# A change to a kernel

A Trainium2 kernel in raw Bass. Each change is traced through the code before it is run; then its result is given, and at the end why.

## The inputs

From the reference program:

~~~python
kernel_name = 'mk_gnn_preln_d2_gnn_r32_a1e572'
~~~

The reference program's inputs, by name, type and shape:

~~~text
x: float32 [3125, 128]
src: int32 [50000]
dst: int32 [50000]
edge_attr_16: float32 [50000, 16]
L0_gnn_W1: float32 [128, 128]
L0_gnn_b1: float32 [128]
L0_gnn_W2: float32 [128, 128]
L0_gnn_b2: float32 [128]
L1_gnn_weights: float32 [5, 128, 256]
L1_gnn_atts: float32 [5, 2, 256]
L1_gnn_biases: float32 [5, 128]
L1_gnn_edge_ws: float32 [5, 256, 16]
L1_gnn_edge_bs: float32 [5, 256]
~~~

## The kernel

This version passes the check below. Parts that the changes do not touch are left out, as marked.

~~~python
from contextlib import ExitStack
import concourse.bass as bass
from concourse import mybir
ALU = mybir.AluOpType
ACT = mybir.ActivationFunctionType
F32 = mybir.dt.float32
BF16 = mybir.dt.bfloat16
I32 = mybir.dt.int32
AX = mybir.AxisListType.X
P = 128
N = 3125
D = 128
E = 50000
H = 2
LAYERS = 5
FA = 16
NT = -(-N // P)
NP = NT * P
K = 28
TILES = 392
REAL = -(-E // P)
GRP = 4
WIN = 24
ROW = D + H
REG = 3
HF = H * FA
EC = HF + 2 * H
BIG = 1e30
LAST_BASE = NP - WIN
SLOPE = 0.2
LN_EPS = 1e-5
SM_EPS = 1e-16
PC = 28
NPC = TILES // PC
PAD_DST = 8191
CH = [K] * 13 + [16, 11]
NC = len(CH)
TC = [sum(CH[:c]) for c in range(NC + 1)]
GROUPS = [(c, t, min(GRP, TC[c + 1] - t)) for c in range(NC) for t in range(TC[c], TC[c + 1], GRP)]
G = len(GROUPS)
GC = [[g for g in range(G) if GROUPS[g][0] == c] for c in range(NC)]
GROUP_OF = [g for g in range(G) for _ in range(GROUPS[g][2])]
RING = 60
SHIFT = 25
NGATH = 5
NAT = 3
TB = 5
GCN_G = TILES // GRP
GCN_C = TILES // K
DOTS = H * NT
TQ = 4
NQ = -(-NT // TQ)
NDUMP = H * K * FA // D
POOL_MUL = (1, 3, 5)
assert TC[NC] == REAL and RING >= SHIFT + NT
def slot(t):
    return (t + SHIFT) % RING
def s_tile_of(c, i):
    n = 3 * c + i // 2
    return n if c < 9 and i % 2 == 1 and i < 6 and n < NT else None
def pool_group(g):
    return g % (K // GRP) in POOL_MUL
def act_groups(g):
    return sum(not pool_group(k) for k in range(g + 1))
def lag(c):
    return max(0, len(GC[c]) - 4)
def in_class(c, layer):
    per = sum(CH[k] for k in range(c % NGATH, NC, NGATH))
    return layer * per + sum(CH[k] for k in range(c % NGATH, c + 1, NGATH))
def program(nc, x, src_rows, src_key, src_flat, dst_col, dst_next_col, dst_flat, dst_first, dst_before,
            attr, W1, b1, W2, b2,
            weights, weightsT, attT, edge_w, edge_b, edge_woT, biases, edge_bias, out):
    with ExitStack() as ctx:
        def sb(name, shape, dt=F32):
            return ctx.enter_context(nc.sbuf_tensor(name, shape, dt))
        def sem(name):
            return ctx.enter_context(nc.semaphore(name))
        table = nc.dram_tensor("table", (NP, ROW), F32, kind="Internal").ap()
        x_mid = nc.dram_tensor("x_mid", (NP, D), F32, kind="Internal").ap()
        lo_dram = nc.dram_tensor("lo_dram", (P, TILES), BF16, kind="Internal").ap()
        v_dram = nc.dram_tensor("v_dram", (LAYERS * 4, D), F32, kind="Internal").ap()
        table_pj = table.rearrange("(j p) f -> p j f", p=P)
        x_mid_pj = x_mid.rearrange("(j p) f -> p j f", p=P)
        x_pj = x.rearrange("(j p) f -> p j f", p=P)
        acc = sb("acc", [P, REG, NP])
        ai_rows = sb("ai_rows", [P, H, NP])
        ring = sb("ring", [P, RING, ROW])
        onehot = sb("onehot", [P, TILES, WIN])
        S = sb("S", [P, NT, H * D])
        est = sb("est", [P, 2, K, EC])
        at = sb("at", [P, NAT, K, FA])
        ai_win = sb("ai_win", [P, K, H, WIN])
        prod = sb("prod", [P, H * K * FA])
        pw = sb("pw", [P, 3, GRP, H, WIN])
        start_add = sb("start_add", [H * K, NC, P], BF16)
# ... lines 96 to 110 left out
        sel = sb("sel", [1, H, P])
        identf = sb("identf", [P, P])
        ones = sb("ones", [P, P])
        Wl = sb("Wl", [P, 2, H * D + H])
# ... lines 115 to 117 left out
        vrow = sb("vrow", [P, H, D])
        V4 = sb("V4", [P, LAYERS, 4])
        v17 = sb("v17", [P, LAYERS, H, FA + 1])
        node_ai = sb("node_ai", [P, H, NT])
        node_aj = sb("node_aj", [P, H, NT])
        noedge = sb("noedge", [P, NT])
        norm_dst = sb("norm_dst", [P, NT])
        c1 = sb("c1", [P, H, NT])
        c2 = sb("c2", [P, H, NT])
        sc = sb("sc", [P, 4, H, NT])
        hT = sb("hT", [P, 2, P])
        y = sb("y", [P, 2, D])
        stat = sb("stat", [P, 6])
        mv = sb("mv", [P, 4])
        eps = sb("eps", [P, 1])
        xt = ring[:, 0:NT, :]
        xmid = ring[:, NT:2 * NT, 0:D]
        Bl = y[0:EC, :, :].rearrange("p b f -> p (b f)")
        dump = prod[:, :].rearrange("p (b f) -> p b f", f=D)
        accf = acc[:, :, :].rearrange("p r n -> p (r n)")
        aif = ai_rows[:, :, :].rearrange("p r n -> p (r n)")
        rowsf = ring[:, :, :].rearrange("p a b -> p (a b)")
        Sf = S[:, :, :].rearrange("p j f -> p (j f)")
        cut = [0]
        def part(base, n, dt=F32):
            words = n if dt != BF16 else (n + 1) // 2
            v = base[:, cut[0]:cut[0] + words]
            cut[0] += words
            return v if dt == F32 else v.bitcast(dt)[:, 0:n]
        key_i = part(accf, TILES, I32)
        lo_i = part(accf, TILES, I32)
        hi_i = part(accf, TILES, I32)
        flat_i = part(accf, TILES, I32)
        dst_f = part(accf, TILES)
        flag_f = part(accf, TILES)
        row0_i = part(accf, TILES + 1, I32)
        row1_i = part(accf, TILES + 1, I32)
# ... lines 155 to 157 left out
        lof = part(accf, TILES, BF16)
        hi_d = part(accf, TILES, BF16)
        norm_src = part(accf, NT)
        s_deg = part(accf, 4 * NT)
        e_rest = part(accf, PC)
        w1s = part(accf, D)
        h0 = part(accf, D)
        h0T = part(accf, 1)
        h0b = part(accf, P)
        xrow = part(accf, D)
        iota_b = part(accf, P, BF16)
        ewo = part(accf, LAYERS * H * (FA + 1)).rearrange("p (l h k) -> p l h k", l=LAYERS, h=H)
        attTs = part(accf, LAYERS * 4).rearrange("p (l q) -> p l q", l=LAYERS)
        cut[0] = max(cut[0], NP)
        r_e = part(accf, TILES)
        dstc_i = part(accf, TILES, I32)
        dstn_i = part(accf, TILES, I32)
        iota_f = part(accf, WIN)
        n_e = part(accf, TILES)
        s_e = part(accf, TILES)
        s_nd = part(accf, NT)
        n_rest = part(accf, NT)
        b1s = part(accf, D)
        gs = part(accf, D)
        assert cut[0] <= REG * NP
        cut[0] = 0
        oh_lo = part(rowsf, 2 * P * PC, BF16).rearrange("p (b l t) -> p b l t", b=2, l=P)
        oh_hi = part(rowsf, 2 * NT * PC, BF16).rearrange("p (b h t) -> p b h t", b=2, h=NT)
        wparts = part(rowsf, 2 * 4 * NT * PC, BF16).rearrange("p (b q h t) -> p b q h t", b=2, q=4, h=NT)
        parts = part(rowsf, 2 * 4 * PC, BF16).rearrange("p (b q t) -> p b q t", b=2, q=4)
        hi_mask = part(rowsf, NT * PC, BF16).rearrange("p (h t) -> p h t", h=NT)
        n_parts = part(rowsf, 3 * NT, BF16).rearrange("p (q h) -> p q h", q=3)
        s_parts = part(rowsf, 3 * NT, BF16).rearrange("p (q h) -> p q h", q=3)
        assert cut[0] <= RING * ROW
        cut[0] = 0
        pre = part(rowsf, 3 * GRP * D).rearrange("p (b k f) -> p b k f", b=3, k=GRP)
        rows = part(rowsf, 3 * GRP * D).rearrange("p (b k f) -> p b k f", b=3, k=GRP)
        assert cut[0] <= P * PC
        cut[0] = 0
        lob = part(aif, 3 * PC * P, BF16).rearrange("p (b e) -> p b e", b=3)
        picked = part(aif, PC * NT).rearrange("p (t h) -> p t h", t=PC)
        iota_i = part(aif, P, I32)
        iotap_i = part(aif, 1, I32)
        iota_p = part(aif, 1)
        assert cut[0] <= H * NP
        cut[0] = 0
        rcur = part(Sf, NC * P, I32).rearrange("p (c e) -> p c e", e=P)
        rprev = part(Sf, NC * P, I32).rearrange("p (c e) -> p c e", e=P)
        rnext = part(Sf, NC * P, I32).rearrange("p (c e) -> p c e", e=P)
        lo_s = part(Sf, TILES, BF16)
        hi_s = part(Sf, TILES, BF16)
        lo_d = part(Sf, TILES, BF16)
        assert cut[0] <= NT * H * D
        estf = est[:, :, :, :].rearrange("p b k e -> p (b k e)")
        iota_rep = estf[:, 0:P * PC // 2].bitcast(BF16).rearrange("p (l t) -> p l t", l=P)
        w2s = ai_win[:, :, :, :].rearrange("p k h w -> p (k h w)")[:, 0:D]
        b2s = ai_win[:, :, :, :].rearrange("p k h w -> p (k h w)")[:, D:2 * D]
        bank = [ctx.enter_context(nc.psum_tensor(f"bank{i}", [P, 512], F32)) for i in range(8)]
        def grp_sum(g, k):
            return bank[g % 3][:, k * REG * WIN:(k + 1) * REG * WIN]
        loaded = sem("loaded")
        loaded_rows = sem("loaded_rows")
        made = sem("made")
        step = sem("step")
        added = sem("added")
        key_in = sem("key_in")
        flat_in = sem("flat_in")
        row_in = sem("row_in")
        dst_in = sem("dst_in")
        sel_set = sem("sel_set")
# ... lines 228 to 280 left out
        acc_zero = sem("acc_zero")
        win_ready = sem("win_ready")
        win_used = sem("win_used")
        al_ready = sem("al_ready")
        al_ps = sem("al_ps")
        scan1 = sem("scan1")
        row_ps = sem("row_ps")
        scan2 = sem("scan2")
        col_ps = sem("col_ps")
        diff_phi = sem("diff_phi")
        diff_al = sem("diff_al")
        exp_phi = sem("exp_phi")
        exp_al = sem("exp_al")
        t_ps = sem("t_ps")
        phi_ps = sem("phi_ps")
        p_ready = sem("p_ready")
        issued = sem("issued")
        sums = sem("sums")
        nsc_ps = sem("nsc_ps")
        nsc_m = sem("nsc_m")
        nsc_e = sem("nsc_e")
        coef = sem("coef")
        u_sb = sem("u_sb")
        self_sb = sem("self_sb")
        y_ps = sem("y_ps")
        y_sb = sem("y_sb")
        h_sb = sem("h_sb")
        row_done = sem("row_done")
        dotted = sem("dotted")
        aj_read = sem("aj_read")
        ai_ps = sem("ai_ps")
        ai_sb = [sem(f"ai_sb{h}") for h in range(H)]
        wv_sb = sem("wv_sb")
        tr_ps = sem("tr_ps")
        tr_sb = sem("tr_sb")
        s_ps = sem("s_ps")
        s_sb = sem("s_sb")
        out_w = sem("out_w")
        block = ctx.enter_context(nc.Block())
        PRE_LOADS = [(srci[:, :], src_rows),
                     (w1s, W1), (b1s, b1.rearrange("(o d) -> o d", o=1).broadcast_to((P, D))),
                     (w2s, W2), (b2s, b2.rearrange("(o d) -> o d", o=1).broadcast_to((P, D))),
                     (xrow[0:1, :], x[0:1, :]),
                     (WTs.rearrange("p l h f -> p (l h f)"), weightsT),
                     (attTs.rearrange("p l q -> p (l q)"), attT),
                     (ewo.rearrange("p l h k -> p (l h k)"), edge_woT)]
        N_LOADS = 16 * len(PRE_LOADS)
        ROW_BLOCKS = [(0, 13, K), (13, 14, CH[13]), (14, 15, CH[14])]
        @block.sync
        def _(sp):
            sp.dma_start(key_i, src_key).then_inc(key_in, 16)
            sp.dma_start(flat_i, src_flat).then_inc(flat_in, 16)
            sp.dma_start(row0_i[0:1, :], dst_first).then_inc(row_in, 16)
            sp.dma_start(row1_i[0:1, :], dst_before).then_inc(row_in, 16)
            sp.dma_start(dstc_i, dst_col).then_inc(dst_in, 16)
            sp.dma_start(dstn_i, dst_next_col).then_inc(dst_in, 16)
            for dst, s in PRE_LOADS:
                sp.dma_start(dst, s).then_inc(loaded, 16)
            lo_flat = lo_dram.rearrange("(o p) t -> o (p t)", o=1)
            def lo_chunk(n):
                c = n % NPC
                sp.dma_start(lob[:, n % 3, :], lo_flat[:, c * PC * P:(c + 1) * PC * P].broadcast_to((P, PC * P)))\
                    .then_inc(lob_in[n % 3], 16)
            sp.wait_ge(lo_sb, 1)
            sp.dma_start(lo_dram, lof).then_inc(lo_w, 16)
            for hh in range(H):
                for dst, off in ((rcur, 1), (rprev, 0), (rnext, 2)):
                    for ca, cb, k in ROW_BLOCKS:
                        v = dst_flat[0, off + TC[ca] * P:off + TC[cb] * P].rearrange("(c r e) -> r c e", r=k, e=P)
                        sp.dma_start(dst[hh * k:(hh + 1) * k, ca:cb, :], v).then_inc(loaded_rows, 16)
# ... lines 351 to 355 left out
            def node_weights(layer):
                sp.dma_start(Wl[:, layer % 2, 0:H * D], weights[layer * P:(layer + 1) * P, :]).then_inc(lay_w, 16)
                sp.dma_start(ebl[:, :], edge_b[layer:layer + 1, :].broadcast_to((P, H * D))).then_inc(lay_w, 16)
                sp.dma_start(biasl[:, :], biases[layer:layer + 1, :].broadcast_to((P, D))).then_inc(lay_w, 16)
                for h in range(H):
                    q = 4 * layer + 2 * h + 1
                    sp.dma_start(vrow[:, h, :], v_dram[q:q + 1, :].broadcast_to((P, D))).then_inc(lay_w, 16)
            def edge_weights(layer):
                sp.dma_start(El[:, :], edge_w[layer * P:(layer + 1) * P, :]).then_inc(lay_e, 16)
                sp.dma_start(Bl, edge_bias[layer * EC:(layer + 1) * EC, :]).then_inc(lay_e, 16)
            def attr_chunk(gc):
                c = gc % NC
                sp.dma_start(at[:, gc % NAT, 0:CH[c], :].rearrange("p k f -> p (k f)"),
                             attr[:, TC[c] * FA:TC[c + 1] * FA]).then_inc(at_in[gc % NAT], 16)
            sp.wait_ge(vT_sb, 1)
# ... lines 371 to 376 left out
            sp.dma_start(xt[:, :, 0:D], x_pj).then_inc(xt_in, 16)
            sp.wait_ge(x2_ready, 1)
            sp.dma_start(x_mid_pj, xt[:, :, 0:D]).then_inc(xmid_w, 16)
            def table_tiles(layer):
                for j in range(0, NT, TB):
                    sp.wait_ge(dotted, layer * DOTS + H * (j + TB))
                    sp.dma_start(table_pj[:, j:j + TB, :], xt[:, j:j + TB, :]).then_inc(table_w, 16)
            for layer in range(LAYERS):
                table_tiles(layer)
                for c in range(NC):
                    gc = layer * NC + c
                    if gc + NAT < LAYERS * NC:
                        sp.wait_ge(est_ready, gc + 1)
                        attr_chunk(gc + NAT)
                    if c == 2:
                        sp.wait_ge(y_ps, NT * (layer + 1))
                        sp.wait_ge(h_sb, NT * (layer + 1))
                        edge_weights(layer)
                    if c == 9:
                        if layer < LAYERS - 1:
                            sp.wait_ge(s_sb, NT * (layer + 1))
                            sp.wait_ge(dotted, DOTS * (layer + 1))
                            node_weights(layer + 1)
            sp.wait_ge(sums, LAYERS * G)
            sp.wait_ge(xmid_w, 16)
            sp.dma_start(xmid, x_mid_pj).then_inc(xmid_in, 16)
            for j in range(NT):
                n = P if j < NT - 1 else N - (NT - 1) * P
                sp.wait_ge(row_done, j + 1)
                sp.dma_start(out[j * P:j * P + n, :], xt[0:n, j, 0:D]).then_inc(out_w, 16)
            sp.wait_ge(out_w, 16 * NT)
        @block.gpsimd
        def _(pool):
            GP = nc.gpsimd
            GP.iota(iota_i, [[1, P]], base=0, channel_multiplier=0).then_inc(made, 1)
            GP.iota(iotap_i, [[0, 1]], base=0, channel_multiplier=1).then_inc(made, 1)
            GP.memset(ones[:, :], 1.0).then_inc(made, 1)
            GP.memset(identf[:, :], 0.0).then_inc(made, 1)
            pool.wait_ge(made, 4)
            GP.affine_select(out=identf[:, :], in_=identf[:, :], compare_op=ALU.not_equal, fill=1.0,
                             base=0, pattern=[[-1, P]], channel_multiplier=1).then_inc(made, 1)
            GP.memset(sel[:, :, :], 0.0).then_inc(sel_set, 1)
            pool.wait_ge(sel_set, 1)
            for h in range(H):
                GP.memset(sel[:, h, h * FA:(h + 1) * FA], 1.0)
                GP.memset(sel[:, h, HF + h:HF + h + 1], 1.0).then_inc(sel_set, 1)
            for g in range(GCN_G):
                z = pre[:, g % 3, :, :]
                if pool_group(g):
                    ts = slice(g * GRP, (g + 1) * GRP)
                    pool.wait_ge(se_ready, g // (K // GRP) + 1)
                    if g >= 3:
                        pool.wait_ge(rows_done, g - 2)
                    GP.tensor_tensor(z, gs.unsqueeze(1).broadcast_to((P, GRP, D)),
                                     s_e[:, ts].unsqueeze(2).broadcast_to((P, GRP, D)), ALU.mult).then_inc(pool_mul, 1)
                    pool.wait_ge(pool_mul, g + 1 - act_groups(g))
                else:
                    pool.wait_ge(pre_mul, act_groups(g))
                GP.tensor_tensor(z, z, b1s.unsqueeze(1).broadcast_to((P, GRP, D)), ALU.add).then_inc(pre_add, 1)
            def clear_tile(n, j):
                pool.wait_ge(y_ps, n + j + 1)
                nc.gpsimd.memset(acc[:, :, j * P:(j + 1) * P], 0.0).then_inc(acc_zero, 1)
            for j in range(NT):
                clear_tile(0, j)
            for layer in range(LAYERS):
                pool.wait_ge(table_w, 16 * (NT // TB) * (layer + 1))
                for t in range(REAL):
                    if t == RING - SHIFT:
                        pool.wait_ge(aj_read, layer + 1)
                    if RING - SHIFT <= t < RING - SHIFT + NT:
                        pool.wait_ge(tr_ps, NT * layer + t - (RING - SHIFT) + 1)
                    if t >= RING and (t == RING or GROUP_OF[t - RING] != GROUP_OF[t - RING - 1]):
                        pool.wait_ge(sums, layer * G + GROUP_OF[t - RING] + 1)
                    c = GROUPS[GROUP_OF[t]][0]
                    nc.gpsimd.indirect_dma_start(
                        out=ring[:, slot(t), :], out_offset=None, in_=table,
                        in_offset=bass.IndirectOffsetOnAxis(ap=srci[:, t:t + 1], axis=0), engine_sem=issued,
                    ).then_inc(gath[c % NGATH], 16)
                for j in range(NT + 3):
                    if j < NT:
                        pool.wait_ge(u_sb, NT * layer + j + 1)
                        nc.gpsimd.tensor_tensor(S[:, j, 0:D], S[:, j, 0:D], S[:, j, D:2 * D], ALU.add)\
                            .then_inc(self_sb, 1)
                    if j >= 3 and layer < LAYERS - 1:
                        clear_tile(NT * (layer + 1), j - 3)
        def ai_copy(copy, engine, layer, q, h):
            a, b = q * TQ * P, min(NP, (q + 1) * TQ * P)
            engine.wait_ge(ai_ps, H * NQ * layer + H * q + h + 1)
            copy(ai_rows[:, h, a:b], bank[4 + h][:, 0:b - a]).then_inc(ai_sb[h], 1)
# ... lines 466 to 473 left out
            def pre_product(g):
                if pool_group(g):
                    return
                act.wait_ge(se_ready, g // (K // GRP) + 1)
                if g >= 3:
                    act.wait_ge(rows_done, g - 2)
                for k in range(GRP):
                    t = g * GRP + k
                    ins = nc.scalar.activation(pre[:, g % 3, k, :], gs, ACT.Copy, scale=s_e[:, t:t + 1])
                ins.then_inc(pre_mul, 1)
# ... lines 484 to 515 left out
            def exps(layer, c):
                gc, hk = layer * NC + c, H * CH[c]
                act.wait_ge(diff_phi, gc + 1)
                nc.scalar.activation(phi[:, 1, :], phi[:, 0, :], ACT.Exp).then_inc(exp_phi, 1)
                act.wait_ge(diff_al, gc + 1)
                nc.scalar.activation(bwd[0:hk, :], bwd[0:hk, :], ACT.Exp).then_inc(exp_al, 1)
            def self_scale(layer, j):
                for h in range(H):
                    ins = nc.scalar.activation(S[:, j, h * D:(h + 1) * D], S[:, j, h * D:(h + 1) * D], ACT.Copy,
                                               scale=c2[:, h, j:j + 1])
                ins.then_inc(u_sb, 1)
            for layer in range(LAYERS):
                n = NT * layer
                def old_rows(q):
                    j0, j1 = q * TQ, min(NT, q * TQ + TQ)
                    act.wait_ge(tr_ps, n + j1)
                    nc.scalar.copy(S[:, j0:j1, D:2 * D],
                                   bank[6 + q % 2][:, 0:(j1 - j0) * P].rearrange("p (j n) -> p j n", n=P)).then_inc(tr_sb, 1)
# ... lines 534 to 561 left out
        def _(pe):
            def hist_chunk(c):
                pe.wait_ge(oh_ready, 2 * (c + 1))
                for k in range(PC):
                    ins = nc.tensor.matmul(bank[k % 4][:, 0:NT], oh_lo[:, c % 2, :, k], oh_hi[:, c % 2, :, k],
                                           start=c == 0 and k < 4, stop=c == NPC - 1 and k >= PC - 4,
                                           skip_group_check=True)
                ins.then_inc(hist_used, 1)
            def look_chunk(c):
                pe.wait_ge(ohT_ready, c + 1)
                if c >= 2:
                    pe.wait_ge(look_used, c - 1)
                for k in range(PC):
                    b, o = 4 + 2 * (c % 2) + k // (PC // 2), k % (PC // 2) * NT
                    for q in range(3):
                        ins = nc.tensor.matmul(bank[b][:, o:o + NT], lob[:, c % 3, k * P:(k + 1) * P],
                                               (n_parts if c < NPC else s_parts)[:, q, :], start=q == 0, stop=q == 2)
                ins.then_inc(look_ps, 1)
            def node_chunk(c):
                pe.wait_ge(w_ready, c + 1)
                for k in range(PC):
                    ins = nc.tensor.matmul(bank[k % 4][:, 0:4 * NT].rearrange("p (q h) -> p q h", q=4),
                                           oh_lo[:, c % 2, :, k], wparts[:, c % 2, :, :, k],
                                           start=c == 0 and k < 4, stop=c == NPC - 1 and k >= PC - 4,
                                           skip_group_check=True)
                ins.then_inc(w_used, 1)
# ... lines 588 to 606 left out
            pe.wait_ge(h0_sb, 1)
            nc.tensor.matmul(bank[5][:, 0:1], h0[0:1, :], ones[0:1, 0:1], start=True, stop=True).then_inc(h0T_ps, 1)
            pe.wait_ge(h0b_sb, 1)
            nc.tensor.matmul(bank[5][:, 128:128 + D], h0b, w1s, start=True, stop=True).then_inc(gs_ps, 1)
            pe.wait_ge(n_ready, 1)
            pe.wait_ge(V4_sb, 1)
# ... lines 613 to 619 left out
            nc.tensor.transpose(bank[3][0:LAYERS * 4, 0:P], V4[:, :, :].rearrange("p l q -> p (l q)"),
                                identf[:, :]).then_inc(vT_ps, 1)
            pe.wait_ge(s_ready, 1)
            look_chunk(NPC)
# ... lines 624 to 646 left out
            def chain_alpha(layer, c):
                gc, hk = layer * NC + c, H * CH[c]
                pe.wait_ge(al_ready, gc + 1)
                nc.tensor.transpose(bank[4][0:hk, 0:P], alpha[:, 0:hk], identf[:, :]).then_inc(al_ps, 1)
            def chain_rows(layer, c):
                gc, hk = layer * NC + c, H * CH[c]
                pe.wait_ge(scan1, gc + 1)
                nc.tensor.matmul(bank[5][0:1, 0:hk], fwd[0:hk, P - 1:P], identf[0:hk, 0:hk], start=True, stop=True)
                nc.tensor.matmul(bank[5][0:1, 64:64 + hk], bwd[0:hk, 0:1], identf[0:hk, 0:hk], start=True, stop=True)\
                    .then_inc(row_ps, 1)
            def chain_cols(layer, c):
                gc, hk = layer * NC + c, H * CH[c]
                pe.wait_ge(scan2, gc + 1)
                for s in range(2):
                    ins = nc.tensor.matmul(bank[5][0:hk, 128 + s:129 + s], cin[0:1, s, 0:hk], ones[0:1, 0:1],
                                           start=True, stop=True)
                ins.then_inc(col_ps, 1)
                pe.wait_ge(exp_phi, gc + 1)
                nc.tensor.matmul(bank[7][:, 0:H], ones[0:1, :], phi[0:1, 1, :], start=True, stop=True)
                for h in range(H):
                    ins = nc.tensor.matmul(bank[7][:, H:H + 1], sel[0:1, h, :], phi[0:1, 1, h:h + 1],
                                           start=h == 0, stop=h == H - 1)
                ins.then_inc(phi_ps, 1)
            def chain_probs(layer, c):
                gc, hk = layer * NC + c, H * CH[c]
                pe.wait_ge(exp_al, gc + 1)
                nc.tensor.transpose(bank[6][:, 0:hk], bwd[0:hk, :], identf[0:hk, 0:hk])
                nc.tensor.transpose(bank[6][:, hk:2 * hk], fwd[0:hk, :], identf[0:hk, 0:hk]).then_inc(t_ps, 1)
            def aggregate(layer, g):
                c, t0, n = GROUPS[g]
                gg, i = layer * G + g, g - GC[c][0]
                pe.wait_ge(p_ready, gg + 1)
                if c < NC - 4 and i <= lag(c):
                    pe.wait_ge(issued, layer * REAL + TC[c + 1] + (2 * i + 1) * CH[c + 1] // (2 * lag(c) + 2))
                if g == GC[c][0]:
                    pe.wait_ge(est_ready, layer * NC + c + 1)
                    pe.wait_ge(gath[c % NGATH], 16 * in_class(c, layer))
                if g >= 3:
                    pe.wait_ge(added, layer * REAL + GROUPS[g - 3][1] + GROUPS[g - 3][2])
                for k in range(n):
                    o, t = grp_sum(g, k), t0 + k
                    nc.tensor.matmul(o[:, 0:H * WIN], ring[:, slot(t), 0:D],
                                     pw[:, g % 3, k, :, :].rearrange("p h w -> p (h w)"), start=True, stop=True)
                    ins = nc.tensor.matmul(o[0:EC, H * WIN:REG * WIN], est[:, c % 2, t - TC[c], :], onehot[:, t, :],
                                           start=True, stop=True)
                ins.then_inc(sums, 1)
            def keep_warm(times):
                for _ in range(times):
                    nc.tensor.matmul(bank[3][:, 0:21 * WIN], identf[:, :],
                                     onehot[:, 0:21, :].rearrange("p t w -> p (t w)"), start=True, stop=True)
            def old_tiles(layer, q):
                n = NT * layer
                if q >= 2:
                    pe.wait_ge(tr_sb, NQ * layer + q - 1)
                for j in range(q * TQ, min(NT, q * TQ + TQ)):
                    pe.wait_ge(h_sb, n + j + 1)
                    o = j % TQ * P
                    nc.tensor.transpose(bank[6 + q % 2][:, o:o + P], xt[:, j, 0:D], identf[:, :]).then_inc(tr_ps, 1)
            def ai_product(layer, q):
                j0, j1 = q * TQ, min(NT, q * TQ + TQ)
                pe.wait_ge(tr_sb, NQ * layer + q + 1)
                for h in range(H):
                    if q:
                        pe.wait_ge(ai_sb[h], NQ * layer + q)
                    nc.tensor.matmul(bank[4 + h][:, 0:(j1 - j0) * P].rearrange("p (j n) -> p j n", n=P),
                                     V4[:, layer, 2 * h:2 * h + 1].broadcast_to((P, P)), S[:, j0:j1, D:2 * D],
                                     start=True, stop=True).then_inc(ai_ps, 1)
            for layer in range(LAYERS):
                n = NT * layer
# ... lines 716 to 719 left out
                ai_product(layer, NQ - 1)
                pe.wait_ge(lay_w, 16 * 5 * (layer + 1))
                pe.wait_ge(wv_sb, layer + 1)
                def self_tile(j):
                    if j:
                        pe.wait_ge(s_sb, n + j)
                    nc.tensor.matmul(bank[3][:, 0:H * D + H], S[:, j, D:2 * D],
                                     Wl[:, layer % 2, :], start=True, stop=True).then_inc(s_ps, 1)
                chain_alpha(layer, 0)
                chain_rows(layer, 0)
                chain_cols(layer, 0)
                chain_probs(layer, 0)
                for c in range(NC):
                    more = c + 1 < NC
                    for i, g in enumerate(GC[c]):
                        aggregate(layer, g)
                        if s_tile_of(c, i) is not None:
                            self_tile(s_tile_of(c, i))
                        if c == 9 and i == 0:
                            pe.wait_ge(s_sb, n + NT)
                        if c == NC - 4 and i == lag(c):
                            keep_warm(6)
                        elif c >= NC - 3 or c == NC - 4 and i > lag(c):
                            keep_warm(1)
                        if more and i == lag(c):
                            chain_alpha(layer, c + 1)
                        if more and i == lag(c) + 1:
                            chain_rows(layer, c + 1)
                        if more and i == lag(c) + 2:
                            chain_cols(layer, c + 1)
                    if more:
                        if c >= NC - 4:
                            keep_warm(1)
                        chain_probs(layer, c + 1)
                        if c >= NC - 4:
                            keep_warm(2)
                pe.wait_ge(added, REAL * (layer + 1))
                pe.wait_ge(El_sum, layer + 1)
                n = NT * (layer + 1)
                def node_sums(a, b):
                    for j in range(a, b):
                        ins = nc.tensor.matmul(bank[7][:, 4 * j:4 * j + 4], acc[:, 2, j * P:(j + 1) * P],
                                               identf[:, HF:EC], start=True, stop=True)
                    if b == NT:
                        ins.then_inc(nsc_ps, 1)
                for j in range(NT):
                    jb, yb = slice(j * P, (j + 1) * P), bank[j % 4]
                    if j < 4:
                        node_sums(7 * j, min(NT, 7 * j + 7))
                    else:
                        pe.wait_ge(y_sb, n + j - 3)
                    nc.tensor.matmul(yb[:, 0:H * D], acc[:, 2, jb], El[:, :], start=True, stop=False,
                                     skip_group_check=True)
                    for h in range(H):
                        ins = nc.tensor.matmul(yb[:, h * D:(h + 1) * D], acc[:, h, jb],
                                               Wl[:, layer % 2, h * D:(h + 1) * D], start=False, stop=h == H - 1,
                                               skip_group_check=True)
                    ins.then_inc(y_ps, 1)
        @block.vector
        def _(v):
            steps = [0]
            def mark(ins):
                steps[0] += 1
                ins.then_inc(step, 1)
                return steps[0]
            def link(ins):
                v.wait_ge(step, mark(ins))
            def unlink():
                v.sem_clear(step)
                steps[0] = 0
            V = nc.vector
# ... lines 791 to 795 left out
            def split_key(key, lo, hi):
                V.tensor_scalar(lo_i, key, P - 1, None, ALU.bitwise_and)
                link(V.tensor_scalar(hi_i, key, 7, None, ALU.arith_shift_right))
                V.tensor_copy(lo, lo_i)
                link(V.tensor_copy(hi, hi_i))
            def one_hots(c, n, lo, hi):
                cs = slice(c * PC, (c + 1) * PC)
                V.tensor_tensor(oh_lo[:, n % 2, :, :], lo[:, cs].unsqueeze(1).broadcast_to((P, P, PC)),
                                iota_rep, ALU.is_equal).then_inc(oh_ready, 1)
                V.tensor_tensor(oh_hi[:, n % 2, :, :], hi[:, cs].unsqueeze(1).broadcast_to((P, NT, PC)),
                                iota_rep[:, 0:NT, :], ALU.is_equal).then_inc(oh_ready, 1)
            v.wait_ge(key_in, 16)
            split_key(key_i, lo_s, hi_s)
            for c in range(NPC):
                if c >= 2:
                    v.wait_ge(hist_used, c - 1)
                one_hots(c, c, lo_s, hi_s)
                if c == 0:
                    v.wait_ge(flat_in, 16)
                    link(V.tensor_scalar(flat_i, flat_i, P - 1, None, ALU.bitwise_and))
                    V.tensor_copy(lof, flat_i).then_inc(lo_sb, 1)
                    v.wait_ge(row_in, 32)
                    V.tensor_copy(row0_f[0:1, :], row0_i[0:1, :]).then_inc(row0_sb, 1)
                    link(V.tensor_copy(row1_f[0:1, :], row1_i[0:1, :]))
                if c == 2:
                    v.wait_ge(dst_in, 32)
                    split_key(dstc_i, lo_d, hi_d)
                if c == 3:
                    v.wait_ge(loaded, N_LOADS)
# ... lines 825 to 827 left out
                if c == 4:
                    v.wait_ge(row0_sb, 1)
                    link(V.tensor_scalar(bases[0:1, :], row0_f[0:1, 0:TILES], float(LAST_BASE), None, ALU.min))
                    for dst, a in ((row_start[0:1, :], row1_f), (row_endR[0:1, ::-1], row0_f)):
                        link(V.tensor_tensor(flag_f[0:1, :], a[0:1, 0:TILES], a[0:1, 1:TILES + 1], ALU.not_equal))
                        link(V.tensor_scalar(dst, flag_f[0:1, :], -BIG, None, ALU.mult))
                if c == 5:
                    v.wait_ge(var_sqrt, 1)
                    link(V.reciprocal(mv[0:1, 3:4], mv[0:1, 2:3]))
                    link(V.tensor_scalar(h0[0:1, :], xrow[0:1, :], mv[0:1, 0:1], mv[0:1, 3:4], ALU.subtract, ALU.mult))
                    link(V.tensor_scalar(h0[0:1, :], h0[0:1, :], 0.0, None, ALU.max))
                    v.sem_inc(h0_sb, 1)
            def transposed_one_hot(n):
                v.wait_ge(lob_in[n % 3], 16 * (n // 3 + 1))
                V.tensor_scalar(lob[:, n % 3, :], lob[:, n % 3, :], iota_p, None, ALU.is_equal).then_inc(ohT_ready, 1)
            v.wait_ge(hist_used, NPC)
            link(V.tensor_copy(norm_src, bank[0][:, 0:NT]))
# ... lines 845 to 877 left out
            def weight_columns(layer):
                V.tensor_copy(Wl[:, layer % 2, H * D:H * D + H], V4[:, layer, 0:4:2]).then_inc(wv_sb, 1)
# ... lines 880 to 928 left out
            def window_one_hots(c):
                cs = slice(c * K, (c + 1) * K)
                V.tensor_tensor(onehot[:, cs, :], r_e[:, cs].unsqueeze(2).broadcast_to((P, K, WIN)),
                                iota_f.unsqueeze(1).broadcast_to((P, K, WIN)), ALU.is_equal).then_inc(onehot_done, 1)
            def chunk_flags(n):
                other, fl, (ca, cb, k) = ([(rprev, start_add)] * len(ROW_BLOCKS) + [(rnext, end_add)] * len(ROW_BLOCKS))[n] +                     (ROW_BLOCKS[n % len(ROW_BLOCKS)],)
                r, cs = slice(0, H * k), slice(ca, cb)
                link(V.tensor_tensor(fl[r, cs, :] if fl is start_add else fl[r, cs, ::-1],
                                     rcur[r, cs, :], other[r, cs, :], ALU.not_equal))
                link(V.tensor_scalar(fl[r, cs, :], fl[r, cs, :], -BIG, None, ALU.mult))
            window_one_hots(0)
            for i in range(3):
                V.memset(bank[i][:, :], 0.0)
            V.memset(acc[:, 0, :], 0.0).then_inc(acc_clean, 1)
            v.wait_ge(acc_clean, 1)
            pick(NPC, s_e)
# ... lines 945 to 947 left out
            def window_bases(t, n):
                _, base = nc.values_load_multi_w_load_instructions(
                    bases[0:1, t:t + n], engines=(mybir.EngineType.DVE,), min_val=0, max_val=LAST_BASE,
                    skip_runtime_bounds_check_because="clamped on the chip")
                return base
            for g in range(GCN_G):
                if g == 0:
                    link(V.tensor_tensor(last_col[:, :], dstc_i, dstn_i, ALU.not_equal))
                    v.wait_ge(loaded_rows, 16 * 6 * len(ROW_BLOCKS))
                    v.wait_ge(sel_set, 1 + H)
                c, i = divmod(g, K // GRP)
# ... lines 959 to 994 left out
            def dot(layer, j, h, out_col):
                d = dots[0]
                dots[0] += 1
                if d >= NDUMP:
                    v.wait_ge(dotted, d - NDUMP + 1)
                V.tensor_tensor_reduce(out=dump[:, d % NDUMP, :], in0=xt[:, j, 0:D], in1=vrow[:, h, :], scale=1.0,
                                              scalar=v17[:, layer, h, FA:FA + 1],
                                              op0=ALU.mult, op1=ALU.add, accum_out=out_col).then_inc(dotted, 1)
# ... lines 1003 to 1036 left out
            def flags(layer, c):
                hk = H * CH[c]
                return start_add[0:hk, c, :], end_add[0:hk, c, :], bank[4][0:hk, 0:P]
            def chain_scan(layer, c):
                gc, k, hk = layer * NC + c, CH[c], H * CH[c]
                st, en, al = flags(layer, c)
                v.wait_ge(al_ps, gc + 1)
                V.tensor_tensor_scan(fwd[0:hk, :], st, al, -BIG, ALU.add, ALU.max)
                V.tensor_tensor_scan(bwd[0:hk, ::-1], en, al[:, ::-1], -BIG, ALU.add, ALU.max).then_inc(scan1, 1)
                if c == 0:
                    V.memset(crow[:, gc % 2, :, 0:1], -BIG)
                else:
                    V.tensor_copy(crow[:, gc % 2, :, 0:1], crow[:, 1 - gc % 2, :, CH[c - 1]:CH[c - 1] + 1])
                link(V.memset(brow[:, :, k:k + 1], -BIG))
            def chain_rows(layer, c):
                gc, k, hk = layer * NC + c, CH[c], H * CH[c]
                b = gc % 2
                v.wait_ge(row_ps, gc + 1)
                for h in range(H):
                    V.tensor_tensor_scan(crow[:, b, h, 1:k + 1], row_start[:, TC[c]:TC[c + 1]],
                                         bank[5][0:1, h * k:(h + 1) * k], crow[:, b, h, 0:1], ALU.add, ALU.max)
                    ins = V.tensor_tensor_scan(brow[:, h, 0:k][:, ::-1], row_endR[:, TILES - TC[c + 1]:TILES - TC[c]],
                                               bank[5][0:1, 64 + h * k:64 + (h + 1) * k][:, ::-1], -BIG,
                                               ALU.add, ALU.max)
                link(ins)
                V.tensor_copy(cin[:, 0, 0:hk].rearrange("p (h k) -> p h k", h=H), crow[:, b, :, 0:k])
                V.tensor_copy(cin[:, 1, 0:hk].rearrange("p (h k) -> p h k", h=H), brow[:, :, 1:k + 1]).then_inc(scan2, 1)
                link(V.tensor_tensor(phi[:, 0, :], crow[:, b, :, 0], brow[:, :, 0], ALU.max))
                V.tensor_tensor(phi[:, 0, :], crow[:, b, :, 0], phi[:, 0, :], ALU.subtract).then_inc(diff_phi, 1)
            def chain_cols(layer, c):
                gc, hk = layer * NC + c, H * CH[c]
                st, en, al = flags(layer, c)
                v.wait_ge(col_ps, gc + 1)
                link(V.tensor_copy(carry_col[0:hk, :], bank[5][0:hk, 128:130]))
                V.tensor_tensor_scan(fwd[0:hk, :], st, al, carry_col[0:hk, 0:1], ALU.add, ALU.max)
                link(V.tensor_tensor_scan(bwd[0:hk, ::-1], en, al[:, ::-1], carry_col[0:hk, 1:2], ALU.add, ALU.max))
                link(V.tensor_tensor(fwd[0:hk, :], fwd[0:hk, :], bwd[0:hk, :], ALU.max))
                V.tensor_tensor(bwd[0:hk, :], al, fwd[0:hk, :], ALU.subtract).then_inc(diff_al, 1)
            def weigh(layer, g):
                c, t, n = GROUPS[g]
                k = t - TC[c]
                V.tensor_tensor(pw[:, g % 3, 0:n, :, :],
                                onehot[:, t:t + n, :].unsqueeze(2).broadcast_to((P, n, H, WIN)),
                                est[:, c % 2, k:k + n, HF:HF + H].unsqueeze(3).broadcast_to((P, n, H, WIN)), ALU.mult)\
                    .then_inc(p_ready, 1)
            def chain_probs(layer, c):
# ... lines 1083 to 1086 left out
                V.tensor_tensor(es[:, :, HF + H:EC], bank[6][:, hk:2 * hk].rearrange("p (h k) -> p k h", h=H),
                                last_col[:, TC[c]:TC[c + 1]].unsqueeze(2).broadcast_to((P, k, H)), ALU.mult)
                V.tensor_tensor(es[:, :, 0:HF].rearrange("p k (h f) -> p k h f", h=H),
                                at[:, gc % NAT, 0:k, :].unsqueeze(2).broadcast_to((P, k, H, FA)),
                                bank[6][:, 0:hk].rearrange("p (h k) -> p k h", h=H).unsqueeze(3)
                                .broadcast_to((P, k, H, FA)), ALU.mult).then_inc(est_ready, 1)
                v.wait_ge(step, done)
                for g in GC[c][0:2]:
                    weigh(layer, g)
            def rescale(layer, c):
                base = window_bases(TC[c], 1)
                v.wait_ge(phi_ps, layer * NC + c + 1)
                if c:
                    v.wait_ge(added, layer * REAL + TC[c])
                col = acc[:, :, bass.ds(base[0], 1)]
                link(V.tensor_tensor(col, col, bank[7][:, 0:REG].unsqueeze(2), ALU.mult))
            def add_group(layer, g):
                _, t, n = GROUPS[g]
                base = window_bases(t, n)
                v.wait_ge(sums, layer * G + g + 1)
                for k in range(n):
                    win = acc[:, :, bass.ds(base[k], WIN)]
                    if layer * REAL + t + k:
                        v.wait_ge(added, layer * REAL + t + k)
                    V.tensor_tensor(win, win, grp_sum(g, k).rearrange("p (r w) -> p r w", r=REG), ALU.add)\
                        .then_inc(added, 1)
            for layer in range(LAYERS):
                final = layer == LAYERS - 1
# ... lines 1115 to 1122 left out
                def self_rows(j):
                    v.wait_ge(s_ps, n + j + 1)
                    V.tensor_copy(node_ai[:, :, j], bank[3][:, H * D:H * D + H])
                    V.tensor_tensor(S[:, j, :], bank[3][:, 0:H * D], ebl[:, :], ALU.add)\
                        .then_inc(s_sb, 1)
# ... lines 1128 to 1137 left out
                for c in range(NC):
                    more = c + 1 < NC
                    rescale(layer, c)
                    q = lag(c)
                    if more and q < 3:
                        for part in range(3):
                            windows_sum(layer, c + 1, part)
                    for i, g in enumerate(GC[c]):
                        if more and q >= 3 and i < 3:
                            windows_sum(layer, c + 1, i)
                        if more and i == q:
                            chain_alpha(layer, c + 1)
                        add_group(layer, g)
                        if i + 2 < len(GC[c]):
                            weigh(layer, GC[c][i + 2])
                        if s_tile_of(c, i) is not None:
                            self_rows(s_tile_of(c, i))
                        if more and i == q:
                            chain_scan(layer, c + 1)
                        if more and i == q + 1:
                            chain_rows(layer, c + 1)
                        if more and i == q + 2:
                            chain_cols(layer, c + 1)
                    if c == 10:
                        if not final:
                            weight_columns(layer + 1)
                        v.wait_ge(lay_e, 32 * (layer + 1))
                        V.tensor_tensor(El[0:EC, :], El[0:EC, :], Bl, ALU.add).then_inc(El_sum, 1)
                    if more:
                        chain_probs(layer, c + 1)
                unlink()
                nh = (P, H, NT)
                a_self, m_new, d_e, d_s = (sc[:, k, :, :] for k in range(4))
                v.wait_ge(s_sb, NT * (layer + 1))
                link(V.tensor_tensor(a_self, node_ai[:, :, :], node_aj[:, :, :], ALU.add))
                link(V.scalar_tensor_tensor(out=a_self, in0=a_self, scalar=SLOPE, in1=a_self,
                                            op0=ALU.mult, op1=ALU.max))
                v.wait_ge(nsc_ps, layer + 1)
                ns = bank[7][:, 0:4 * NT].rearrange("p (j q) -> p q j", q=4)
                link(V.tensor_tensor(d_e, ns[:, 2:4, :], noedge[:, :].unsqueeze(1).broadcast_to(nh), ALU.add))
                link(V.tensor_copy(c1[:, :, :], ns[:, 0:2, :]))
                link(V.tensor_tensor(m_new, d_e, a_self, ALU.max))
                link(V.tensor_tensor(d_e, d_e, m_new, ALU.subtract))
                link(V.tensor_tensor(d_s, a_self, m_new, ALU.subtract))
                v.sem_inc(nsc_m, 1)
                v.wait_ge(nsc_e, layer + 1)
                link(V.tensor_tensor(c1[:, :, :], c1[:, :, :], d_e, ALU.mult))
                link(V.tensor_tensor(c1[:, :, :], c1[:, :, :], d_s, ALU.add))
                link(V.tensor_scalar(c1[:, :, :], c1[:, :, :], SM_EPS, float(H), ALU.add, ALU.mult))
                link(V.reciprocal(m_new, c1[:, :, :]))
                link(V.tensor_tensor(c2[:, :, :], d_s, m_new, ALU.mult))
                v.sem_inc(coef, 1)
                link(V.tensor_tensor(c1[:, :, :], d_e, m_new, ALU.mult))
                n = NT * (layer + 1)
                if final:
                    v.wait_ge(xmid_in, 16)
                else:
                    v.wait_ge(lay_w, 16 * 5 * (layer + 2))
                for j in range(NT):
                    yb, yj = bank[j % 4], y[:, j % 2, :]
                    v.wait_ge(y_ps, n + j + 1)
                    if not final and j >= 2:
                        v.wait_ge(h_sb, n + j - 1)
                    v.wait_ge(self_sb, NT * layer + j + 1)
                    half = mark(V.scalar_tensor_tensor(out=yj, in0=yb[:, 0:D], scalar=c1[:, 0, j:j + 1],
                                                       in1=S[:, j, 0:D], op0=ALU.mult, op1=ALU.add))
                    if not final and j >= 1:
                        v.wait_ge(h_sb, n + j)
                        dot(layer + 1, j - 1, 0, xt[:, j - 1, D:D + 1])
                    v.wait_ge(step, half)
                    ins = V.scalar_tensor_tensor(out=yj, in0=yb[:, D:2 * D], scalar=c1[:, 1, j:j + 1],
                                                 in1=yj, op0=ALU.mult, op1=ALU.add).then_inc(y_sb, 1)
                    if not final and j >= 1:
                        dot(layer + 1, j - 1, 1, xt[:, j - 1, D + 1:D + 2])
                    if final:
# ... lines 1213 to 1218 left out
_INS = ['x', 'src_rows', 'src_key', 'src_flat', 'dst_col', 'dst_next_col', 'dst_flat', 'dst_first',
        'dst_before', 'attr', 'W1', 'b1', 'W2', 'b2',
        'weights', 'weightsT', 'attT', 'edge_w', 'edge_b', 'edge_woT', 'biases', 'edge_bias']
def kernel(x, src, dst, edge_attr_16, L0_gnn_W1, L0_gnn_b1, L0_gnn_W2, L0_gnn_b2, L1_gnn_weights, L1_gnn_atts,
# ... lines 1223 to 1230 left out
    def padded(a, n, fill):
        return np.concatenate([a, np.full((n - a.shape[0],) + a.shape[1:], fill, a.dtype)])
    def columns(a):
        a = a.reshape((TILES, P) + a.shape[1:])
        return np.ascontiguousarray(np.swapaxes(a, 0, 1)).reshape(P, -1)
    src0 = columns(padded(src, slots, 0))
    d1 = padded(dst, slots + 1, PAD_DST)
    flat = np.concatenate([np.full(1, PAD_DST - 1, dst.dtype), padded(dst, slots + P, PAD_DST)]).reshape(1, -1)
    edge_rows = np.zeros((LAYERS, P, H * D), np.float32)
    bias_rows = np.zeros((LAYERS, EC, H * D), np.float32)
    for h in range(H):
        cols = slice(h * D, (h + 1) * D)
        edge_rows[:, h * FA:(h + 1) * FA, cols] = ew.transpose(0, 2, 1)[:, :, cols]
        edge_rows[:, HF + h, cols] = eb[:, cols]
        bias_rows[:, HF + h, cols] = bi
    arrays = dict(
        x=padded(x, NP, 0),
# ... lines 1248 to 1263 left out
    for name in _INS:
        a = np.ascontiguousarray(arrays[name])
        feeds[f"in_{name}"] = a
        args.append(nc.dram_tensor(f"in_{name}", a.shape, mybir.dt.from_np(a.dtype), kind="ExternalInput").ap())
    result = nc.dram_tensor("result", (N, D), F32, kind="ExternalOutput").ap()
# ... lines 1269 to 1272 left out
~~~

## The check

Each version is built for the chip and then run in the instruction-level simulator with its race detector on. The run must end, and the outputs must be finite and agree with the reference within bounds. A version can fail by a data race, a semaphore race, a deadlock, NaN or inf, wrong values, a read of memory that it has not written, or a refusal by the build. The simulator fills memory that was never written with NaN and refuses most reads of bytes that still belong to an earlier tile.

## Change 1, to the kernel above

~~~diff
--- before.py
+++ after.py
@@ -24,6 +24,7 @@
 ROW = D + H
 REG = 3
 HF = H * FA
+QD = 32
 EC = HF + 2 * H
 BIG = 1e30
 LAST_BASE = NP - WIN
@@ -33,7 +34,7 @@
 PC = 28
 NPC = TILES // PC
 PAD_DST = 8191
-CH = [K] * 13 + [16, 11]
+CH = [8, 16] + [K] * 12 + [20, 11]
 NC = len(CH)
 TC = [sum(CH[:c]) for c in range(NC + 1)]
 GROUPS = [(c, t, min(GRP, TC[c + 1] - t)) for c in range(NC) for t in range(TC[c], TC[c + 1], GRP)]
@@ -55,9 +56,11 @@
 assert TC[NC] == REAL and RING >= SHIFT + NT
 def slot(t):
     return (t + SHIFT) % RING
+SELF_AT = [(c, i) for c in range(NC) for i in range(1, len(GC[c]), 2)][:NT]
+SELF_OF = {at: n for n, at in enumerate(SELF_AT)}
+assert len(SELF_AT) == NT and SELF_AT[-1][0] < NC - 5
 def s_tile_of(c, i):
-    n = 3 * c + i // 2
-    return n if c < 9 and i % 2 == 1 and i < 6 and n < NT else None
+    return SELF_OF.get((c, i))
 def pool_group(g):
     return g % (K // GRP) in POOL_MUL
 def act_groups(g):
@@ -133,6 +136,7 @@
         xt = ring[:, 0:NT, :]
         xmid = ring[:, NT:2 * NT, 0:D]
         Bl = y[0:EC, :, :].rearrange("p b f -> p (b f)")
+        nsT = prod[:, 0:NT * QD].rearrange("p (j n) -> p j n", n=QD)
         dump = prod[:, :].rearrange("p (b f) -> p b f", f=D)
         accf = acc[:, :, :].rearrange("p r n -> p (r n)")
         aif = ai_rows[:, :, :].rearrange("p r n -> p (r n)")
@@ -173,6 +177,9 @@
         dstc_i = part(accf, TILES, I32)
         dstn_i = part(accf, TILES, I32)
         iota_f = part(accf, WIN)
+        lo_s = part(accf, TILES, BF16)
+        hi_s = part(accf, TILES, BF16)
+        lo_d = part(accf, TILES, BF16)
         n_e = part(accf, TILES)
         s_e = part(accf, TILES)
         s_nd = part(accf, NT)
@@ -204,9 +211,6 @@
         rcur = part(Sf, NC * P, I32).rearrange("p (c e) -> p c e", e=P)
         rprev = part(Sf, NC * P, I32).rearrange("p (c e) -> p c e", e=P)
         rnext = part(Sf, NC * P, I32).rearrange("p (c e) -> p c e", e=P)
-        lo_s = part(Sf, TILES, BF16)
-        hi_s = part(Sf, TILES, BF16)
-        lo_d = part(Sf, TILES, BF16)
         assert cut[0] <= NT * H * D
         estf = est[:, :, :, :].rearrange("p b k e -> p (b k e)")
         iota_rep = estf[:, 0:P * PC // 2].bitcast(BF16).rearrange("p (l t) -> p l t", l=P)
@@ -296,7 +300,6 @@
         p_ready = sem("p_ready")
         issued = sem("issued")
         sums = sem("sums")
-        nsc_ps = sem("nsc_ps")
         nsc_m = sem("nsc_m")
         nsc_e = sem("nsc_e")
         coef = sem("coef")
@@ -325,7 +328,7 @@
                      (attTs.rearrange("p l q -> p (l q)"), attT),
                      (ewo.rearrange("p l h k -> p (l h k)"), edge_woT)]
         N_LOADS = 16 * len(PRE_LOADS)
-        ROW_BLOCKS = [(0, 13, K), (13, 14, CH[13]), (14, 15, CH[14])]
+        ROW_BLOCKS = [(a, b, CH[a]) for a, b in ((0, 1), (1, 2), (2, NC - 2), (NC - 2, NC - 1), (NC - 1, NC))]
         @block.sync
         def _(sp):
             sp.dma_start(key_i, src_key).then_inc(key_in, 16)
@@ -392,7 +395,7 @@
                         sp.wait_ge(y_ps, NT * (layer + 1))
                         sp.wait_ge(h_sb, NT * (layer + 1))
                         edge_weights(layer)
-                    if c == 9:
+                    if c == 10:
                         if layer < LAYERS - 1:
                             sp.wait_ge(s_sb, NT * (layer + 1))
                             sp.wait_ge(dotted, DOTS * (layer + 1))
@@ -735,7 +738,7 @@
                         aggregate(layer, g)
                         if s_tile_of(c, i) is not None:
                             self_tile(s_tile_of(c, i))
-                        if c == 9 and i == 0:
+                        if c == 10 and i == 0:
                             pe.wait_ge(s_sb, n + NT)
                         if c == NC - 4 and i == lag(c):
                             keep_warm(6)
@@ -756,17 +759,9 @@
                 pe.wait_ge(added, REAL * (layer + 1))
                 pe.wait_ge(El_sum, layer + 1)
                 n = NT * (layer + 1)
-                def node_sums(a, b):
-                    for j in range(a, b):
-                        ins = nc.tensor.matmul(bank[7][:, 4 * j:4 * j + 4], acc[:, 2, j * P:(j + 1) * P],
-                                               identf[:, HF:EC], start=True, stop=True)
-                    if b == NT:
-                        ins.then_inc(nsc_ps, 1)
                 for j in range(NT):
                     jb, yb = slice(j * P, (j + 1) * P), bank[j % 4]
-                    if j < 4:
-                        node_sums(7 * j, min(NT, 7 * j + 7))
-                    else:
+                    if j >= 4:
                         pe.wait_ge(y_sb, n + j - 3)
                     nc.tensor.matmul(yb[:, 0:H * D], acc[:, 2, jb], El[:, :], start=True, stop=False,
                                      skip_group_check=True)
@@ -1158,7 +1153,7 @@
                             chain_rows(layer, c + 1)
                         if more and i == q + 2:
                             chain_cols(layer, c + 1)
-                    if c == 10:
+                    if c == 11:
                         if not final:
                             weight_columns(layer + 1)
                         v.wait_ge(lay_e, 32 * (layer + 1))
@@ -1172,8 +1167,12 @@
                 link(V.tensor_tensor(a_self, node_ai[:, :, :], node_aj[:, :, :], ALU.add))
                 link(V.scalar_tensor_tensor(out=a_self, in0=a_self, scalar=SLOPE, in1=a_self,
                                             op0=ALU.mult, op1=ALU.max))
-                v.wait_ge(nsc_ps, layer + 1)
-                ns = bank[7][:, 0:4 * NT].rearrange("p (j q) -> p q j", q=4)
+                v.wait_ge(added, REAL * (layer + 1))
+                for q in range(P // QD):
+                    ins = V.transpose(nsT[q * QD:(q + 1) * QD, :, :],
+                                      acc[QD:2 * QD, 2, :].rearrange("p (j q n) -> p q j n", q=P // QD, n=QD)[:, q, :, :])
+                link(ins)
+                ns = nsT[:, :, 0:4].rearrange("p j q -> p q j")
                 link(V.tensor_tensor(d_e, ns[:, 2:4, :], noedge[:, :].unsqueeze(1).broadcast_to(nh), ALU.add))
                 link(V.tensor_copy(c1[:, :, :], ns[:, 0:2, :]))
                 link(V.tensor_tensor(m_new, d_e, a_self, ALU.max))
~~~

### Trace

1. Hunks in order.
- `QD = 32`: a new constant.
- `CH` becomes `[8, 16] + [K]*12 + [20, 11]`. This changes `NC`, `TC`, `GROUPS`, `GC`, gather classes, `est`/`at` slots and the flag tensors.
- `SELF_AT`/`SELF_OF` replace the formula in `s_tile_of`.
- `nsT` is a view of `prod`.
- `lo_s`, `hi_s`, `lo_d` move from `Sf` to `accf`.
- `nsc_ps` is dropped.
- `ROW_BLOCKS` has five blocks.
- `node_weights` and the `s_sb` wait move to `c == 10`, and the `El` addition to `c == 11`.
- `node_sums` (PE, bank 7) goes. Four `V.transpose` calls read `acc[32:64, 2, :]` and write `nsT`.

2. Chunk totals. 8 + 16 + 336 + 20 + 11 = 391 = `REAL`, and `NC` = 16. Groups per chunk: 8 gives 2, 16 gives 4, 28 gives 7 (twelve times), 20 gives 5, 11 gives 3. `G` = 2+4+84+5+3 = 98, equal to the old 13*7+4+3. The assert on `TC[NC]` holds.

3. Self tiles. Odd `i` gives 1 slot in chunk 0, 2 in chunk 1, and 3 in each of chunks 2 to 8, which is 24; the 25th is (9, 1). The assert wants 9 < 11, which holds. PE and Vector use the same map, and `pe.wait_ge(s_sb, n + NT)` at c = 10 comes after Vector's `self_rows` at c = 9, so bank 3 is free for `keep_warm`.

4. Views. `nsT` needs 25*32 = 800 of the 896 words of `prod`. `Sf` now holds 3*16*128 = 6144 of 6400 words. In `accf` the printed parts before `max` sum to 4450 words and the later ones to 2878 with the 588 moved words, 7328 in all; three lines are left out, and 2272 words remain for them. The moved names lie past `NP`, outside the memset of `acc[:, 0, :]`. The builder assert is in the code, but its value cannot be formed completely.

5. SBUF growth. `start_add` gains 128*2 = 256 bytes per partition; `end_add`, whose allocation is not printed, should gain the same if shaped alike. The total includes unseen lines 96 to 110 and cannot be formed, so a space refusal stays an open, small possibility.

6. `ROW_BLOCKS`: (0,1,8), (1,2,16), (2,14,28), (14,15,20), (15,16,11). The loads are 2*3*5 = 30 DMAs and the wait is `16 * 6 * len(ROW_BLOCKS)` = 480, which equals 30*16. The calls of `chunk_flags` are in lines left out, so how many of the ten run is not visible.

7. Gather classes. Can chunk 5 fill the count for chunk 0? Chunk 5 starts at t = 8+16+84 = 108, and that gather waits for the sums of tile 48, which PE issues after its chunk 0 wait. Chunk 15 and the next layer's chunk 0 share class 0, but the next layer's gathers wait on `table_w`, after the layer's sums. No mixing.

8. Transposes. `acc[QD:2*QD, 2, :]` viewed as j=25, q=4, n=32 gives [32, 25, 32], and the output `nsT[q*32:(q+1)*32]` has the same shape. VectorE transposes in 32x32 blocks, as the Trainium skill's Vector page says, so columns 0:4 of each block carry rows 32..35 = `HF..EC`, the four that `identf[:, HF:EC]` picked. One input and one output, both SBUF.

9. The removed `v.wait_ge(nsc_ps, layer + 1)` is replaced by `v.wait_ge(added, REAL * (layer + 1))`, which covers the window additions. Could Pool clear `acc` while the transposes read it? `clear_tile` from j = 3 follows `pool.wait_ge(u_sb, ...)`, and `self_scale` reads `c2`, written after `link(ins)` of the transposes. ACT's wait for `coef` is in lines left out. Nothing printed breaks the order.

10. Does each chunk still have enough groups for the interleaved chain? `lag(c)` = `max(0, len(GC[c]) - 4)`. The loops use `i == lag(c)`, `i == lag(c) + 1` and `i == lag(c) + 2`, so a chunk with `more` needs at least lag + 3 groups.
- 28-tile chunks: len 7, lag 3, i = 3, 4, 5. All exist.
- Chunk 14: len 5, lag 1, i = 1, 2, 3. All exist.
- Chunk 1: len 4, lag 0, i = 0, 1, 2. All exist.
- Chunk 15: len 3, but `more` is false.
- Chunk 0: len 2, lag 0, needing i = 0, 1, 2, while `enumerate(GC[0])` gives only i = 0, 1.

11. Chunk 0, layer 0, on PE. i = 0: `aggregate(0, 0)` and `chain_alpha(0, 1)`. i = 1: `aggregate(0, 1)`, `self_tile(0)`, `chain_rows(0, 1)`. The loop ends, so `chain_cols(0, 1)` is never issued. Next is `chain_probs(layer, c + 1)` with `pe.wait_ge(exp_al, gc + 1)`, a wait for 2. The prologue runs the chain only for chunk 0, giving `exp_al` = 1.

12. Vector in the same chunk. i = 0: `chain_alpha(0, 1)`, `chain_scan(0, 1)`. i = 1: `chain_rows(0, 1)`, ending in the `diff_phi` increment to 2. `chain_cols(0, 1)`, the place of `.then_inc(diff_al, 1)`, is skipped too. `diff_al` stays at 1, provided the prologue lines left out serve chunk 0 only, as PE's printed prologue does.

13. ACT: `exps` for gc = 1 passes `diff_phi` at 2, increments `exp_phi`, then stops at `act.wait_ge(diff_al, gc + 1)`, needing 2. Can anything else raise `diff_al`? The next source is `chain_cols(0, 2)` on Vector in chunk 1. Vector must first pass `rescale(0, 1)`, which waits `phi_ps` for 2. `phi_ps` rises only in PE's `chain_cols`; PE's next one is in chunk 1, behind its own `exp_al` wait from step 11.

14. The cycle is PE on `exp_al` ≥ 2, ACT on `diff_al` ≥ 2, Vector on `phi_ps` ≥ 2 at the latest (or earlier inside its partly unseen `chain_probs`), which only PE can give. Extra unseen Vector work cannot help, since PE's whole chunk loop and prologue are printed and hold no other `chain_cols(0, 1)`.

15. Remaining: with `NC` = 16, `crow[:, gc % 2]` and `est[:, c % 2]` still alternate. `node_weights` at c = 10 and `weight_columns` at c = 11 touch disjoint columns of `Wl`. No further fault there.

16. Weighing. The transposes and moved views close or stay open only on unseen lines, and they are not needed for the finding. The missing third group in chunk 0 stops every schedule in the first chunk of the first layer, before any transpose runs. Space and the unseen `chunk_flags` calls are only possible faults. The forecast is a hang after chunk 0.

Verdict before the run: it deadlocks (chance of passing: 3 in 100).

### Result

The version deadlocked.

~~~text
DeadlockException: Deadlock detected!
simulate(): machine quiescent with 15 timeline(s) still parked — deadlock:
  Core 0: DVE waits for PE, PE waits for ACT, ACT waits for DVE.
  Core 0: DVE is stuck at I-40204 (TensorCopy, kernel.py:1081): t_ps (Sem184) is 1 and must be >= 2. PE I-27914 (Matmult, kernel.py:677) would add 1, but comes 1 instruction after I-27913, where PE is stuck; 78 more instructions would add to it.
  Core 0: PE is stuck at I-27913 (Matmult, kernel.py:676): exp_al (Sem183) is 1 and must be >= 2. ACT I-9098 (Activation, kernel.py:524) would add 1, but ACT i
~~~

## Trying a fix

Steps 10 to 14 found it: exp_al (Sem183) is 1 at PE's I-27913, and DVE's I-40204 needs t_ps 2; the message is cut inside PE's line. Both engines must issue chain_cols(layer, 1) after chunk 0's two groups; issuing it after the loop keeps the 8-tile chunk.

~~~diff
--- before.py
+++ after.py
@@ -751,4 +751,6 @@
                         if more and i == lag(c) + 2:
                             chain_cols(layer, c + 1)
+                    if more and len(GC[c]) <= lag(c) + 2:
+                        chain_cols(layer, c + 1)
                     if more:
                         if c >= NC - 4:
@@ -1154,4 +1156,6 @@
                         if more and i == q + 2:
                             chain_cols(layer, c + 1)
+                    if more and len(GC[c]) <= lag(c) + 2:
+                        chain_cols(layer, c + 1)
                     if c == 11:
                         if not final:
~~~

Only chunk 0 has 2 <= 0 + 2, so each engine adds one chain_cols per layer, after chain_rows and before chain_probs, the order of the other chunks. That gives col_ps, phi_ps and diff_al their second counts. No space is added. The hang may have hidden a fault in the moved views, the five row blocks or the transposes, whose neighbours are partly left out; the printed counts agree, so a pass is likely. Chance of passing: 83 in 100.

The patched version passed the check.

The run confirms that the missing `chain_cols` calls were the fault; the patched version was not run on a chip. It cures this, since both engines now issue the stage, and keeps the 8-tile chunk. No group of chunk 0 remains behind that stage to overlap it, while each other chunk with a successor has one. The two hunks were not tested apart. A one-group chunk would also skip `chain_rows`, which the patch does not supply.

## Why change 1 failed

The rule comes from the code. A chunk with `more` needs at least `lag(c) + 3` groups, or each stage that its loop leaves out has to be issued behind the loop on both engines. Before the change every chunk with a successor had 7 or 4 groups, one more than `lag(c) + 3`, which protected these lines. A chip should hang too, because Vector's next `diff_al` increment stands behind its own wait for `t_ps`; not run.

The trace in hindsight. Step 10 decided it, and steps 11 to 13 give the engines and the semaphores. Step 14 left open where Vector stops; the result settles it inside `chain_probs`, before the `phi_ps` wait of `rescale`.

Step 14 is false in "PE's whole chunk loop and prologue are printed": four lines just before `ai_product(layer, NQ - 1)` are left out. The printed calls and the reported values still carry the finding. Step 12 rested on the unprinted Vector prologue, as it said.

The counts in steps 2, 3, 4, 6 and 7 recount correctly. The space doubt of step 5 is settled by the build. The transposes of step 8 were not reached in the failing run; the patched version keeps them, with the moved views and the five row blocks, and passes.

To carry over. When chunk sizes change in a loop that issues pipeline stages at fixed group indices, compute for every chunk with a successor whether the last index, here `lag(c) + 2`, is below `len(GC[c])`. A stage skipped on both engines leaves its semaphore short.
